# A change to a kernel

A Trainium2 kernel in raw Bass. Each change is traced through the code before it is run; then its result is given, and at the end why.

## The inputs

The reference program's inputs, by name, type and shape:

~~~text
x: float32 [3125, 128]
src: int32 [100000]
dst: int32 [100000]
edge_attr_64: float32 [100000, 64]
edge_type_16: int32 [100000]
L0_gnn_We1: float32 [320, 32]
L0_gnn_be1: float32 [32]
L0_gnn_We2: float32 [32, 128]
L0_gnn_be2: float32 [128]
L0_gnn_Wn1: float32 [256, 64]
L0_gnn_bn1: float32 [64]
L0_gnn_Wn2: float32 [64, 128]
L0_gnn_bn2: float32 [128]
L1_gnn_W: float32 [128, 128]
L1_gnn_a_src: float32 [4, 32]
L1_gnn_a_tgt: float32 [4, 32]
L2_gnn_W: float32 [128, 128]
L2_gnn_a_left: float32 [16, 8]
L2_gnn_a_right: float32 [16, 8]
L2_gnn_bias: float32 [128]
L3_gnn_bases: float32 [8, 128, 128]
L3_gnn_coefficients: float32 [16, 8]
L3_gnn_w_self: float32 [128, 128]
~~~

## The kernel

This version passes the check below. Parts that the changes do not touch are left out, as marked.

~~~python
import math
from contextlib import ExitStack
from itertools import chain
import concourse.bass as bass
from concourse import mybir
ALU = mybir.AluOpType
ACT = mybir.ActivationFunctionType
AX = mybir.AxisListType
F32 = mybir.dt.float32
I32 = mybir.dt.int32
BF16 = mybir.dt.bfloat16
SP, DVE, ACTE = mybir.EngineType.SP, mybir.EngineType.DVE, mybir.EngineType.Activation
F16 = mybir.dt.float16
P = 128
# ... lines 15 to 19 left out
D = 128
# ... lines 21 to 23 left out
TILES = 4
BLOCK = TILES * P
HALF_TILES = TILES // 2
HALF = HALF_TILES * P
N_HALVES = (N_EDGES + N_BINS * (HALF - 1)) // HALF
UNROLL = 16
GROUP = 8
WIDE = 2 * GROUP
# ... lines 32 to 34 left out
EDGE_D = 64
N_REL, N_BASES = 16, 8
HID1, HID2 = 32, 64
IN_D = EDGE_D + HID1
# ... lines 39 to 56 left out
    for _ in extra:
        pass
def pipeline(eng, stages, unroll=UNROLL):
# ... lines 60 to 67 left out
    with eng.Fori(head // unroll, N_BLOCKS // unroll) as i:
        for c in range(unroll):
            for lag, fn in stages:
                at = c - lag
                fn(i * unroll + at, i + at // unroll, at % unroll)
# ... lines 73 to 93 left out
    def sb(self, name, shape, dt=F32):
        return self.ctx.enter_context(self.nc.sbuf_tensor(f"{self.tag}_{name}", shape, dt))
# ... lines 96 to 104 left out
def constants(nc, g):
    with Core(nc, "con") as c:
# ... lines 107 to 109 left out
        def _(gp):
# ... lines 111 to 117 left out
            ch.do(gp.iota(g.iota[:], pattern=[[1, P]], base=1, channel_multiplier=0,
                          allow_small_or_imprecise_dtypes=True))
            ch.do(gp.iota(g.iota_blocks[:], pattern=[[1, N_HALVES]], base=0, channel_multiplier=0,
                          allow_small_or_imprecise_dtypes=True))
            ch.do(gp.iota(g.iota_p[:], pattern=[[0, 1]], base=0, channel_multiplier=1,
                          allow_small_or_imprecise_dtypes=True))
# ... lines 124 to 130 stand in the diff
        (g.be2[:], args["be2"].unsqueeze(1)),
        (g.w1[:], args["W1"]), (g.w2[:], args["W2"]),
        (g.a1[:, 0, :], args["a_src"].rearrange("h f -> (h f)").partition_broadcast(P)),
        (g.a1[:, 1, :], args["a_tgt"].rearrange("h f -> (h f)").partition_broadcast(P)),
        (g.a2[:, 0, :], args["a_left"].rearrange("c h -> (c h)").partition_broadcast(P)),
        (g.a2[:, 1, :], args["a_right"].rearrange("c h -> (c h)").partition_broadcast(P)),
# ... lines 137 to 139 left out
def first_weights(g, args):
    return [
        (g.w0[:, 0:HID1], args["We1"][0:D, :]), (g.w0[:, HID1:IN_D], args["Wn1"][0:D, :]),
        (g.w0[:, IN_D:P], args["We1"][D:2 * D, :]),
        (g.bias0[:, HID1:IN_D], args["bn1"].partition_broadcast(P)),
        (g.bias0[:, IN_D:P], args["be1"].partition_broadcast(P)),
# ... lines 146 to 149 left out
def bin_counts(v, sort, s_count, n):
    for a in range(N_BINS):
        if a >= len(sort.in_bin):
            v.wait_ge(s_count, n + a + 1 - len(sort.in_bin))
        v.tensor_scalar(sort.in_bin[a % len(sort.in_bin)], sort.bin_f[:], float(a), 0.0, ALU.is_equal, ALU.add,
                        accum_out=sort.counts[:, a:a + 1]).then_inc(s_count, 1)
        yield
def block_tables(v, ch, g, sort, turn, bins_i, bins_f, starts):
    s_row, s_col, s_past, s_tab = turn
    total = sort.p_total[:, 0:N_BINS]
    yield ch.do(v.tensor_single_scalar(sort.upto[:], total, float(HALF - 1), ALU.add))
    yield ch.do(v.tensor_copy(sort.blocks_i[:], sort.upto[:]))
    yield ch.do(v.tensor_single_scalar(sort.blocks_i[:], sort.blocks_i[:], HALF.bit_length() - 1,
# ... lines 163 to 165 left out
    ch.do(v.scalar_tensor_tensor(sort.step[:], sort.blocks[:], float(-HALF), total, ALU.mult, ALU.add))
# ... lines 167 to 181 left out
    yield v.scalar_tensor_tensor(starts[:], g.iota_blocks[:, 0:N_HALVES], float(HALF), sort.p_tab[:, 0:N_HALVES],
# ... lines 183 to 208 left out
        ins = v.tensor_single_scalar(p_i[:, bit:bit + 1], p_i[:, 0:1], bit, ALU.logical_shift_right)
# ... lines 210 to 222 left out
    for _ in range(SRC_AT - 4):
# ... lines 224 to 262 left out
def relation_weights(v, g, s_in, s_wall):
# ... lines 264 to 266 left out
    for r in range(0, N_REL, 4):
        wall = g.wall[:, r:r + 4, :]
        for b in range(N_BASES):
            ge(v, s_wall, n)
            v.tensor_tensor(g.part[:] if b else wall, g.bases[:, b, :].unsqueeze(1).broadcast_to(wide),
                            per_base[:, r:r + 4, b:b + 1].broadcast_to(wide), ALU.mult).then_inc(s_wall, 1)
            n += 1
            yield
            if b:
                v.wait_ge(s_wall, n)
                v.tensor_tensor(wall, wall, g.part[:], ALU.add).then_inc(s_wall, 1)
# ... lines 278 to 301 left out
        low, high, less, more = a[:, :, 0:step], a[:, :, size - 1:step - 1:-1], b[:, :, 0:step], b[:, :, step:size]
    else:
        a, b = (w.rearrange("p (n two s) -> p n two s", two=2, s=step) for w in (here, there))
        low, high, less, more = a[:, :, 0, :], a[:, :, 1, :], b[:, :, 0, :], b[:, :, 1, :]
# ... lines 306 to 377 left out
def positions(v, ch, sort, pos_i, s_mm, s_pick, s_pos):
# ... lines 379 to 383 left out
    for a in range(N_BINS):
        if a >= PICKS:
            v.wait_ge(s_pos, a - PICKS + 1)
        ch.do(v.tensor_single_scalar(sort.in_bin[0], sort.bin_f[:], float(a), ALU.is_equal))
        ch.do(v.tensor_tensor_scan(sort.rank[:], sort.in_bin[0], sort.in_bin[0], 0.0, ALU.add, ALU.max))
        ins = v.scalar_tensor_tensor(sort.pick[:, a % PICKS, :], sort.rank[:], sort.base[0:SORT_P, a:a + 1],
                                     sort.in_bin[0], ALU.add, ALU.mult)
# ... lines 391 to 402 left out
def as_blocks(rec_dram):
    return rec_dram.rearrange("(k p t) w -> p k (t w)", p=P, t=HALF_TILES)
def opening(nc, g, args, edges_dram, rec_d_dram):
    with Core(nc, "ord") as c:
# ... lines 407 to 411 left out
        sort.bin_f, hot = c.sb("bin_f", [SORT_P, SORT_J], BF16), c.sb("hot", [SORT_P, SORT_J])
# ... lines 413 to 430 left out
        ht, stage = c.sb("ht", [D, N_ROWS]), c.sb("stage", [P, N_BINS, HID1])
# ... lines 432 to 436 left out
        s_dst, s_src, s_next, s_z, s_v, s_cnt, s_mm, s_flag, s_recs, s_out, s_emp, s_em, s_done, s_sc, s_id, s_vu, \
            s_w0, s_upick, s_upos, s_node, s_back, s_aims, s_tidy, s_put, s_slot, s_mean, s_std, s_rstd, s_h, s_t, \
            s_tc, s_m, s_mc, s_row, s_count = (
                c.sem(n) for n in
                "dst src next z v cnt mm flag recs out emp em done sc id vu w0 upick upos node back aims tidy put "
# ... lines 442 to 448 left out
        def _(sp):
            first, loads = first_weights(g, args), weight_loads(g, args)
            sp.dma_start(dst_i[:], args["dst"].rearrange(by_edge, p=SORT_P)).then_inc(s_dst, 16)
# ... lines 452 to 457 left out
            sp.dma_start(next_i[0:SORT_P - 1, :],
                         args["dst"].rearrange(by_edge, p=SORT_P)[1:SORT_P, 0:1],
# ... lines 460 to 471 left out
            for n in (3, len(groups) - 1):
                bins = slice(0 if n == 3 else 16, groups[n][-1] + 1)
# ... lines 474 to 479 left out
            with sp.If(unsorted > 0):
                sp.wait_ge(s_emp, 2)
                sp.dma_start(as_blocks(rec_d_dram), g.rec_d[:].rearrange("p (k t) w -> p k (t w)", t=HALF_TILES)
                             ).then_inc(s_em, 16)
                sp.wait_ge(s_sc, 16 * SORT_J)
                for n in range(2):
                    blocks = slice(n * SORT_K * BLOCK, (n + 1) * SORT_K * BLOCK)
# ... lines 487 to 495 left out
        def _(act):
            act.wait_ge(s_dst, 16)
            act.copy(dst_f, dst_i[:]).then_inc(s_recs, 1)
            for n, bins in enumerate(chunks):
# ... lines 500 to 504 left out
                here = slice(bins[0], bins[-1] + 1)
# ... lines 506 to 516 left out
            for n in range(len(groups) + 1):
                if n < len(groups):
                    for a in groups[n]:
                        ins = act.activation(g.H[:, a, :], g.X[:, a, :], ACT.Relu, bias=g.std[:, a:a + 1],
# ... lines 521 to 524 left out
                    act.wait_ge(s_t, n)
                    act.copy(ht[:, bins[0] * P:(bins[-1] + 1) * P],
                             p_t[(n - 1) % 2][:, 0:len(bins) * P]).then_inc(s_tc, 1)
        @block.vector
        def _(v):
            ch = Chain(v, s_v)
# ... lines 531 to 536 stand in the diff
            for n, _ in enumerate(bin_counts(v, sort, s_count, 0)):
                if n == N_BINS - 6:
                    v.wait_ge(s_next, 16)
                    ch.do(v.tensor_copy(next_f[:], next_i[:]))
                    v.wait_ge(s_recs, 1)
                    v.tensor_tensor(hot[:, 0:SORT_J - 1], dst_f[:, 0:SORT_J - 1], dst_f[:, 1:SORT_J], ALU.is_gt)
                    ch.do(v.tensor_tensor(hot[:, SORT_J - 1:SORT_J], dst_f[:, SORT_J - 1:SORT_J], next_f[:], ALU.is_gt))
                    ch.do(v.tensor_reduce(down[:], hot[:], AX.X, ALU.max))
# ... lines 545 to 551 left out
            def keep_nodes(n):
                bins = groups[n]
                here, wide = slice(bins[0], bins[-1] + 1), [P, len(bins), IN_D]
                made = p_m[n % 3][:, 0:len(bins) * P].rearrange("p (a f) -> p a f", f=P)
                v.wait_ge(s_m, n + 1)
                v.tensor_copy(stage[:, here, :], made[:, :, 0:HID1])
                v.tensor_tensor(g.dst0[:, here, :], made[:, :, HID1:P],
                                g.bias0[:, HID1:P].unsqueeze(1).broadcast_to(wide), ALU.add).then_inc(s_mc, 1)
# ... lines 560 to 566 left out
            v.tensor_tensor(g.keep[:, 1:N_HALVES], bins_f[:, 1:N_HALVES], bins_f[:, 0:N_HALVES - 1], ALU.is_equal)
            v.tensor_scalar(g.node[:], bins_f[:], float(P), g.iota_p[:], ALU.mult, ALU.add)
            ch.do(v.tensor_single_scalar(sort.none[0:1, :], g.first[0:1, :], float(N_EDGES - HALF), ALU.min))
# ... lines 570 to 575 left out
            with v.If(unsorted > 0):
# ... lines 577 to 582 left out
                for n in range(2):
# ... lines 584 to 587 left out
                    by_node = sort_rows(v, s_u, slots_a.bitcast(F32), slots_b.bitcast(F32), HALF).bitcast(I32)
# ... lines 589 to 637 left out
        def _(gp):
            gp.iota(recs[:, :, 2], pattern=[[1, SORT_J]], base=0, channel_multiplier=SORT_J).then_inc(s_id, 1)
            gp.iota(recs[:, :, 3].bitcast(F32), pattern=[[1, SORT_J]], base=0, channel_multiplier=SORT_J,
                    allow_small_or_imprecise_dtypes=True).then_inc(s_id, 1)
            gp.memset(g.rec_d[:], 0).then_inc(s_emp, 1)
            gp.wait_ge(s_emp, 1)
            gp.memset(g.rec_d[:, :, 1:2].bitcast(F32), float(-2 * N_ROWS)).then_inc(s_emp, 1)
            gp.iota(g.words[:], pattern=[[1 << INDEX_BIT, WORDS]], base=0,
# ... lines 646 to 649 left out
            with gp.If(unsorted > 0):
                gp.wait_ge(s_done, 1)
                gp.wait_ge(s_em, 16)
                for j in range(SORT_J):
                    gp.indirect_dma_start(rec_d_dram, bass.IndirectOffsetOnAxis(pos_i[:, j:j + 1], axis=0),
                                          recs[:, j, :], None).then_inc(s_sc, 16)
                gp.iota(slot_no, pattern=[[1, BLOCK]], base=0, channel_multiplier=0).then_inc(s_slot, 1)
                gp.iota(row_base, pattern=[[0, 1]], base=0, channel_multiplier=BLOCK,
                        allow_small_or_imprecise_dtypes=True).then_inc(s_slot, 1)
                for n in range(2):
                    gp.wait_ge(s_tidy, n + 1)
                    for j in range(BLOCK):
                        gp.indirect_dma_start(tidy[:, j, :], None, rec_d_dram,
                                              bass.IndirectOffsetOnAxis(slots_a[:, j:j + 1], axis=0)).then_inc(s_put, 16)
TURNS_AT, SUMS_AT = 7, 10
def source_tables(v, ch, g, sort, turn, bins_f, first_s, s_cnt):
# ... lines 666 to 668 left out
    yield ch.do(v.tensor_single_scalar(sort.none[0:1, :], first_s[0:1, :], float(P * WORDS - HALF), ALU.min))
    yield ch.do(v.tensor_copy(g.start_s[:], sort.none[0:1, :]))
THREE = [range(a, min(a + 3, N_BINS)) for a in range(0, N_BINS, 3)]
def span(bins):
    return slice(bins[0], bins[-1] + 1)
# ... lines 674 to 742 left out
        mm = pe.transpose(p_t[n % len(p_t)][:, i * P:(i + 1) * P], g.H[:, a, :], g.ident[:])
# ... lines 744 to 748 left out
def attention_nodes(nc, g, layer, tables):
    heads = 4 if layer == 1 else 8
    f, wide = D // heads, D + 2 * heads
    with Core(nc, f"n{layer}") as c:
# ... lines 753 to 762 left out
        def _(v):
# ... lines 764 to 767 left out
            rows = g.a1 if layer == 1 else g.a2
# ... lines 769 to 823 left out
        def _(sp):
            if layer == 1:
                sp.wait_ge(s_one, 1)
            rows = tables.rearrange("(a n) f -> n a f", a=N_BINS)
            for n in range(2, len(THREE), 3):
                here = slice(THREE[n - 2][0], THREE[n][-1] + 1)
                sp.wait_ge(s_mc, n + 1)
                sp.dma_start(rows[:, here, :], whole[:, here, :]).then_inc(s_row, 16)
            sp.wait_ge(s_row, 48)
def relation_nodes(nc, g, tables):
    with Core(nc, "n3") as c:
# ... lines 835 to 850 left out
        def _(v):
# ... lines 852 to 861 left out
            for a in range(N_BINS):
                if a:
                    next(tables_s, None)
                for part in (0, 2, 4):
                    n = 5 * a + part
                    v.wait_ge(s_m, n + 1)
                    if part == 0:
                        v.tensor_tensor(g.X[:, a, :], g.X[:, a, :], p_m[n % banks][:, 0:D], ALU.add).then_inc(s_mc, 1)
                        continue
                    if part == 2 and a >= ring:
                        v.wait_ge(s_out[a % ring], 16 * (a // ring))
                    v.tensor_copy(stage[:, a % ring, (part - 1) * 512:part * 512], p_m[n % banks][:]).then_inc(s_mc, 1)
# ... lines 874 to 883 left out
        def _(act):
# ... lines 885 to 888 left out
            for a in range(N_BINS):
                for part in (1, 3):
                    n = 5 * a + part
                    act.wait_ge(s_m, n + 1)
                    if part == 1 and a >= ring:
                        act.wait_ge(s_out[a % ring], 16 * (a // ring))
                    act.copy(stage[:, a % ring, (part - 1) * 512:part * 512], p_m[n % banks][:]).then_inc(s_ma, 1)
# ... lines 896 to 903 left out
        def _(pe):
# ... lines 905 to 908 left out
            def out(a, part, w):
                n = 5 * a + part
# ... lines 911 to 932 left out
        def _(sp):
            rows = tables.rearrange("(a n r) f -> a n (r f)", a=N_BINS, n=P)
            for a in range(N_BINS):
                sp.wait_ge(s_mc, 3 * a + 3)
                sp.wait_ge(s_ma, 2 * a + 2)
                sp.dma_start(rows[a], stage[:, a % ring, :]).then_inc(s_out[a % ring], 16)
            for n in range(ring):
                sp.wait_ge(s_out[n], 16 * len(range(n, N_BINS, ring)))
def rec_f(rec, k):
    return rec[:, bass.ds(k * TILES, TILES), 1:2].bitcast(F32).broadcast_to([P, TILES, P])
# ... lines 943 to 947 left out
def halves_of(nc, engine, table, most):
    values = []
    def two(k, b):
        if b % AT_ONCE == 0:
            where = table[0:1, bass.ds(2 * k, 2 * AT_ONCE)]
# ... lines 953 to 957 left out
def tick(eng, sem):
    eng.sem_inc(sem, 1)
def gather_stages(act, gp, rec, words, index, rows, tables, s_ix, s_g, s_tick, s_free, ring=UNROLL):
    per = 16 * TILES * len(rows)
    def lay(k, q, b):
        ge(act, s_g[b], q * per)
        for n, w in enumerate(words):
            ins = act.copy(index[b][:, n, :], rec[:, bass.ds(k * TILES, TILES), w])
        ins.then_inc(s_ix, 1)
    def gather(k, q, b):
        ge(gp, s_free, k - (ring - 1))
        gp.wait_ge(s_ix, k + 1)
        tick(gp, s_tick)
        for n in range(len(rows)):
            for t in range(TILES):
                gp.indirect_dma_start(rows[n][b][:, t, :], None, tables[n],
                                      bass.IndirectOffsetOnAxis(index[b][:, n, t:t + 1], axis=0)).then_inc(s_g[b], 16)
    return lay, gather
def edge_mlp(nc, g, args, edge_attr, edges_dram, rec_d_dram):
    with Core(nc, "mlp") as c:
        hot = [c.sb(f"hot{b}", [P, TILES, P]) for b in range(RING)]
        index = [c.sb(f"index{b}", [P, 2, TILES], I32) for b in range(UNROLL)]
        row = [c.sb(f"row{b}", [P, TILES, IN_D]) for b in range(UNROLL)]
        aim = [c.sb(f"aim{b}", [P, BLOCK], I32) for b in range(UNROLL)]
# ... lines 982 to 988 stand in the diff
        less = c.sb("less", [P, D])
        own = [c.sb(f"own{b}", [P, TILES]) for b in range(2)]
        p_row, p_h1, p_h2, p_sum = (c.ps(n) for n in "row h1 h2 sum".split())
        p_em, p_nm = (c.ps(n, (P, 2 * BLOCK))[:].rearrange("p (h f) -> p h f", h=2)[:, :, 0:HALF]
                      for n in ("em", "nm"))
        s_g, s_tick = c.sems("g", UNROLL), c.sem("tick")
        (s_ix, s_init, s_hot, s_turn, s_turned, s_dst, s_h1, s_h1r, s_em, s_emr, s_h2, s_h2r, s_nm, s_nmr,
         s_sum, s_acc) = (c.sem(n) for n in
                          "ix init hot turn turned dst h1 h1r em emr h2 h2r nm nmr sum acc".split())
        s_e, s_r, s_aim = c.sems("e", UNROLL), c.sems("r", UNROLL), c.sems("aim", UNROLL)
        s_own, s_loc, s_hot_t, s_q, s_neg, s_ord, s_res, s_src = (
            c.sem(n) for n in "own loc hot_t q neg ord res src".split())
        g.source = [g.H[0:SORT_P].rearrange("p a f -> p (a f)")[:, n * SORT_J:(n + 1) * SORT_J].bitcast(I32) for n in range(4)]
        block = c.block()
        src_rows = [r[:, :, EDGE_D:IN_D] for r in row]
        io = (g.rec_d, (0, 2), index, (src_rows,), (g.tab0,), s_ix, s_g, s_tick, s_turn)
        @block.gpsimd
        def _(gp):
            gp.sem_inc(s_init, 1)
            unsorted = gp.value_load(g.unsorted[0:1, 0:1], min_val=0, max_val=1)
            def gather_edges(k, q, b):
                with gp.If(unsorted > 0):
                    for t in range(TILES):
                        gp.indirect_dma_start(row[b][:, t, 0:EDGE_D], None, edge_attr,
                                              bass.IndirectOffsetOnAxis(index[b][:, 1, t:t + 1], axis=0)
# ... lines 1014 to 1016 left out
        def _(sp):
            unsorted = sp.value_load(g.unsorted[0:1, 0:1], min_val=0, max_val=1)
            halves = halves_of(nc, SP, g.start, N_EDGES - HALF)
            def records_to(half):
                return g.rec_d[:, bass.ds(half * HALF_TILES, HALF_TILES), :].rearrange("p t w -> p (t w)")
            def load_run(k, q, b):
                ge(sp, s_turn, k - (UNROLL - 1))
                ge(sp, s_hot_t, k - (UNROLL - 1))
                tick(sp, s_tick)
                for h, start in halves(k, b):
                    edges, tiles = slice(h * HALF, (h + 1) * HALF), slice(h * HALF_TILES, (h + 1) * HALF_TILES)
                    sp.dma_start(records_to(2 * k + h),
                                 edges_dram[bass.ds(start, HALF), :].rearrange("(p t) w -> p (t w)", p=P)
                                 ).then_inc(s_r[b], 16)
                    sp.dma_start(aim[b][:, edges], args["dst"][bass.ds(start, HALF)].partition_broadcast(P)
                                 ).then_inc(s_aim[b], 16)
                    sp.dma_start(row[b][:, tiles, 0:EDGE_D],
                                 edge_attr[bass.ds(start, HALF), :].rearrange("(p t) f -> p t f", p=P)
                                 ).then_inc(s_e[b], 16 * HALF_TILES)
            def load_sorted(k, q, b):
                ge(sp, s_turn, k - (UNROLL - 1))
                ge(sp, s_hot_t, k - (UNROLL - 1))
                tick(sp, s_tick)
                for h in range(2):
                    edges = slice(h * HALF, (h + 1) * HALF)
                    sp.dma_start(records_to(2 * k + h), g.rec_b_dram[bass.ds((2 * k + h) * HALF, HALF), :].rearrange(
                        "(p t) w -> p (t w)", p=P)).then_inc(s_r[b], 16)
                    sp.dma_start(aim[b][:, edges], g.dst_d_dram[bass.ds((2 * k + h) * HALF, HALF)].partition_broadcast(P)
                                 ).then_inc(s_aim[b], 16)
            def load_source(k, q, b):
                if isinstance(k, int) and k == SRC_AT:
                    sp.wait_ge(s_res, 1)
                    for tile, key in zip(g.source, ("src", "dst", "type")):
# ... lines 1050 to 1054 left out
            tick(sp, s_tick)
        @block.scalar
        def _(act):
# ... lines 1058 to 1060 left out
                act.wait_ge(s_r[b], 32 * (q + 1))
                lay(k, q, b)
            def turned(k, q, b):
                act.wait_ge(s_turn, k + 1)
                ge(act, s_h1, k - 1)
                act.copy(row_t[b % 2][:], p_row[0:IN_D, :]).then_inc(s_turned, 1)
# ... lines 1067 to 1073 stand in the diff
                act.activation(em[b % 2][:].rearrange("p (h f) -> p h f", h=2), p_em, ACT.Relu,
                               bias=g.be2[:]).then_inc(s_emr, 1)
            def h2_relu(k, q, b):
                act.wait_ge(s_h2, k + 1)
                ge(act, s_nm, k - 1)
                act.activation(h2[b % 2][:], p_h2[:, 0:HALF], ACT.Relu).then_inc(s_h2r, 1)
            pipeline(act, [(0, lay_both), (3, turned), (5, h2_relu), (4, h1_relu), (4, em_relu)])
        @block.tensor
        def _(pe):
            pe.wait_ge(s_init, 2)
            def turn(k, q, b):
                ge(pe, s_turned, k)
                pe.wait_ge(s_e[b], 16 * TILES * (q + 1))
                pe.wait_ge(s_g[b], 16 * TILES * (q + 1))
                tick(pe, s_tick)
                for t in range(TILES):
                    mm = pe.transpose(p_row[0:IN_D, t * P:(t + 1) * P], row[b][:, t, :], g.ident[:])
# ... lines 1091 to 1104 stand in the diff
            def mm_h1(k, q, b):
# ... lines 1106 to 1131 stand in the diff
                ge(pe, s_nmr, k)
                pe.wait_ge(s_h2r, k + 1)
                tick(pe, s_tick)
                for t in range(2):
                    for n in range(2):
                        rows = slice(n * HID2, (n + 1) * HID2)
                        mm = pe.matmul(p_nm[:, n, t * P:(t + 1) * P], h2[b % 2][rows, t * P:(t + 1) * P],
                                       g.wn2[rows, :], start=True, stop=True)
                mm.then_inc(s_nm, 1)
            def mm_sum(k, q, b):
                ge(pe, s_acc, 2 * k)
                pe.wait_ge(s_hot, k + 1)
                pe.wait_ge(s_nmr, k + 1)
                for t in range(TILES):
                    mm = pe.matmul(half_sum(p_sum, t // HALF_TILES, D + 1), hot[b % RING][:, t, :], nm[b % 2][:, t, :],
                                   start=(t % HALF_TILES == 0), stop=(t % HALF_TILES == HALF_TILES - 1))
                mm.then_inc(s_sum, 1)
            pipeline(pe, [(1, turn), (3, mm_h2), (2, mm_h1), (4, mm_sum), (2, mm_em), (3, mm_nm), (2, mm_q)])
# ... lines 1150 to 1156 stand in the diff
            v.sem_inc(s_init, 1)
            v.wait_ge(s_init, 2)
            def localize(k, q, b):
                words = g.rec_d[:, bass.ds(k * TILES, TILES), :]
                target, edge = words[:, :, 1].bitcast(F32), words[:, :, 3].bitcast(F32)
                v.wait_ge(s_r[b], 32 * (q + 1))
                both = [P, 2, HALF_TILES]
                first, shift = (n[:, bass.ds(2 * k, 2)].unsqueeze(2).broadcast_to(both) for n in (g.first, g.shift))
# ... lines 1165 to 1170 left out
            def make_hot_t(k, q, b):
                v.wait_ge(s_aim[b], 32 * (q + 1))
                ge(v, s_q, k - (RING - 1))
                for h in range(2):
                    ins = aimed(v, g, hot_t[b % RING], aim[b], k, h)
                ins.then_inc(s_hot_t, 1)
# ... lines 1177 to 1184 stand in the diff
                tick(v, s_tick)
                for h, a in dst_bins(k, b):
                    ins = v.tensor_copy(dst[b % RING][:, h:h + 1, :], g.dst0[:, bass.ds(a, 1), :])
                ins.then_inc(s_dst, 1)
            def nm_relu(k, q, b):
                v.wait_ge(s_nm, k + 1)
                ge(v, s_sum, k - 1)
                v.tensor_tensor(nm[b % 2][:, :, 0:D].rearrange("p (h t) f -> p h t f", h=2),
                                p_nm.rearrange("p h (t f) -> p h t f", f=D),
                                less[:].unsqueeze(1).unsqueeze(1).broadcast_to([P, 2, TILES // 2, D]),
                                ALU.max).then_inc(s_nmr, 1)
            unrolled([(5, add_sum(nc, v, g, g.bin_d, p_sum, D + 1, 1, s_sum, s_acc, s_tick)), (4, nm_relu),
                      (0, localize), (0, make_hot_t), (0, bring_dst), (2, make_hot)],
                     source_words(v, g, s_ord, s_res, s_src), 4)
RING = 4
def half_sum(bank, h, width):
    return bank[:, h * HALF:h * HALF + width]
def aimed(v, g, hot_t, aim, k, h):
    edges = slice(h * HALF, (h + 1) * HALF)
    return v.tensor_scalar(hot_t[:, edges].rearrange("n (t p) -> n t p", p=P), aim[:, edges].rearrange(
        "n (p t) -> n t p", p=P), g.node[:, bass.ds(2 * k + h, 1)], None, ALU.is_equal)
def add_sum(nc, v, g, bin_of, p_sum, width, ring, s_sum, s_acc, s_tick):
    bins = halves_of(nc, DVE, bin_of, N_BINS - 1)
    def fn(k, q, b):
        bank = p_sum if ring == 1 else p_sum[b % ring]
        tick(v, s_tick)
        both = bins(k, b)
        v.wait_ge(s_sum, k + 1)
        for h, a in both:
            ge(v, s_acc, 2 * k + h)
            there = g.acc[:, bass.ds(a, 1), 0:width]
            v.tensor_tensor(there, there, half_sum(bank, h, width).unsqueeze(1), ALU.add).then_inc(s_acc, 1)
# ... lines 1217 to 1236 left out
def relation_sum(nc, g):
    with Core(nc, "rel") as c:
        hot = [c.sb(f"hot{b}", [P, TILES, P]) for b in range(UNROLL)]
# ... lines 1240 to 1243 left out
        row = [c.sb(f"row{b}", [P, TILES, D]) for b in range(UNROLL)]
        p_sum, p_iota = [c.ps(f"sum{b}") for b in range(2)], c.ps("iota")
        iota = p_iota[:, 0:P]
        s_g, s_word, s_tick = c.sems("g", UNROLL), c.sems("word", UNROLL), c.sem("tick")
        s_ix, s_hot, s_sum, s_acc, s_node, s_turn, s_loc, s_iota = (
            c.sem(n) for n in "ix hot sum acc node turn loc iota".split())
        block = c.block()
        io = (None, (0,), index, (row,), (g.tab3,), s_ix, s_g, s_tick, s_sum)
        @block.sync
        def _(sp):
            halves = halves_of(nc, SP, g.start_s, P * WORDS - HALF)
            def load(k, q, b):
                ge(sp, s_node, k - (UNROLL - 1))
                tick(sp, s_turn)
                for h, start in halves(k, b):
                    sp.dma_start(word[b][:, h * HALF_TILES:(h + 1) * HALF_TILES],
                                 g.words_dram[bass.ds(start, HALF)].rearrange("(p t) -> p t", p=P)
# ... lines 1261 to 1266 left out
        def _(pe):
            def mm_sum(k, q, b):
                ge(pe, s_acc, 2 * (k - 1))
                pe.wait_ge(s_hot, k + 1)
                pe.wait_ge(s_g[b], 16 * TILES * (q + 1))
                for t in range(TILES):
                    mm = pe.matmul(half_sum(p_sum[b % 2], t // HALF_TILES, D), hot[b][:, t, :], row[b][:, t, :],
                                   start=(t % HALF_TILES == 0), stop=(t % HALF_TILES == HALF_TILES - 1))
# ... lines 1275 to 1277 left out
        def _(v):
            v.tensor_copy(iota, g.iota[:]).then_inc(s_iota, 1)
            v.wait_ge(s_iota, 1)
            def decode(k, q, b):
# ... lines 1282 to 1285 left out
                ge(v, s_hot, k - 1)
                v.tensor_single_scalar(node_i[b % 2][:], word[b][:], KEY_BIT, ALU.logical_shift_right).then_inc(s_node, 1)
                v.wait_ge(s_node, k + 1)
                shift = g.shift_s[:, bass.ds(2 * k, 2)].unsqueeze(2).broadcast_to([P, 2, HALF_TILES])
                v.tensor_tensor(local[b % 2][:].rearrange("p (h t) -> p h t", h=2),
                                node_i[b % 2][:].rearrange("p (h t) -> p h t", h=2), shift, ALU.add).then_inc(s_loc, 1)
            def make_hot(k, q, b):
                ge(v, s_sum, k - (UNROLL - 1))
                v.wait_ge(s_loc, k + 1)
                v.tensor_tensor(hot[b][:], iota.unsqueeze(1).broadcast_to([P, TILES, P]),
                                local[b % 2][:].unsqueeze(2).broadcast_to([P, TILES, P]),
                                ALU.is_equal).then_inc(s_hot, 1)
            pipeline(v, [(0, decode), (0, make_hot), (UNROLL - 4, add_sum(nc, v, g, g.bin_s, p_sum, D, 2, s_sum, s_acc, s_tick))])
def softmax_sum(nc, g, args):
    H, f = 4, D // 4
    W = H * (f + 1)
    ROW = W + H
    LANES = GROUP * H
    cells = [P, GROUP, TILES, H]
    with Core(nc, "gat") as c:
        rows = c.sb("row", [P, WIDE, TILES, ROW])
        index = [c.sb(f"index{b}", [P, 1, TILES], I32) for b in range(WIDE)]
        aim = [c.sb(f"aim{b}", [P, BLOCK], I32) for b in range(RING)]
        hot_t = [c.sb(f"hot_t{b}", [P, BLOCK]) for b in range(RING)]
        hot = [c.sb(f"hot{b}", [P, TILES, P]) for b in range(4)]
# ... lines 1311 to 1316 left out
        same = lane[:, 5 * BLOCK:6 * BLOCK + 1]
        sums = c.sb("sums", [P, 2, 2 * GROUP, ROW])
# ... lines 1319 to 1327 left out
        s_g, s_aim, s_tick = c.sems("g", WIDE), c.sems("aim", RING), c.sem("tick")
        (s_ix, s_init, s_hot_t, s_tgt, s_t, s_low, s_fifth, s_e, s_loc, s_lane, s_laned, s_run, s_top, s_back, s_less,
         s_wgt, s_msg, s_hot, s_sum, s_kept, s_most, s_arg, s_fade, s_part, s_scaled, s_mul, s_acc, s_gap, s_shown) = (
            c.sem(n) for n in ("ix init hot_t tgt t low fifth e loc lane laned run top back less wgt msg hot sum kept "
                               "most arg fade part scaled mul acc gap shown").split())
# ... lines 1333 to 1350 left out
        def _(sp):
            unsorted = sp.value_load(g.unsorted[0:1, 0:1], min_val=0, max_val=1)
            halves = halves_of(nc, SP, g.start, N_EDGES - HALF)
            def aim_run(k, q, b):
                ge(sp, s_hot_t, k - (RING - 1))
                tick(sp, s_tick)
                for h, start in halves(k, b):
                    sp.dma_start(aim[b % RING][:, h * HALF:(h + 1) * HALF],
                                 args["dst"][bass.ds(start, HALF)].partition_broadcast(P)
                                 ).then_inc(s_aim[b % RING], 16)
            def aim_sorted(k, q, b):
                ge(sp, s_hot_t, k - (RING - 1))
                tick(sp, s_tick)
                sp.dma_start(aim[b % RING][:], g.dst_d_dram[bass.ds(k * BLOCK, BLOCK)].partition_broadcast(P)
                             ).then_inc(s_aim[b % RING], 32)
# ... lines 1366 to 1371 left out
        def _(act):
# ... lines 1373 to 1381 left out
            def bring_local(k, n, b, q):
# ... lines 1383 to 1385 left out
                act.copy(local[:, side(b)], here.unsqueeze(3).broadcast_to([P, TILES, GROUP, H])).then_inc(s_loc, 1)
# ... lines 1387 to 1407 left out
            def make_hot(k, q, b):
                act.wait_ge(s_gap, k + 1)
                ge(act, s_sum, k - 3)
                act.activation(hot[b % 4][:], gap[b % 2][:], ACT.Relu, scale=-1.0, bias=1.0).then_inc(s_hot, 1)
            def keep_sum(k, q, b):
                act.wait_ge(s_sum, k + 1)
                ge(act, s_acc, 2 * (k - (WIDE - 1)))
                at = b % GROUP * 2
                act.copy(sums[:, side(b), at:at + 2, :], p_sum[b % 2][:].rearrange("p (h w) -> p h w", h=2)[:, :, 0:ROW]).then_inc(s_kept, 1)
# ... lines 1417 to 1423 left out
        def _(pe):
            pe.wait_ge(s_init, 2)
            def take(k, q, b):
# ... lines 1427 to 1430 left out
                for t in range(TILES):
                    at = t * LANES + b % GROUP * H
# ... lines 1433 to 1445 left out
            def back(k, n, b, q):
                ge(pe, s_wgt, n)
                pe.wait_ge(s_top, n + 1)
                for side_at, lane_from in enumerate((lane_top, lane_mark)):
                    for t in range(TILES):
                        at = (side_at * TILES + t) * LANES
# ... lines 1452 to 1454 left out
            def mm_sum(k, q, b):
                ge(pe, s_kept, k - 1)
                pe.wait_ge(s_hot, k + 1)
# ... lines 1458 to 1464 left out
        def _(v):
# ... lines 1466 to 1471 left out
            def make_hot_t(k, q, b):
                v.wait_ge(s_aim[b % RING], 32 * (4 * q + b // RING + 1))
# ... lines 1474 to 1491 left out
            def tops(k, n, b, q):
# ... lines 1493 to 1495 left out
                v.tensor_tensor(joined[:, :, 1:HALF], far[:, :, 1:HALF], node[:, :, 0:HALF - 1],
                                ALU.is_equal).then_inc(s_run, 1)
# ... lines 1498 to 1510 left out
            def message(k, q, b):
                v.wait_ge(s_wgt, 2 * q + side(b) + 1)
                part = rows[:, b, :, 0:W].rearrange("p t (h f) -> p t h f", h=H)
# ... lines 1514 to 1531 left out
            def scale(k, n, b, q):
# ... lines 1533 to 1535 left out
                part = sums[:, side(b), :, 0:W].rearrange("p i (h f) -> p i h f", h=H)
                v.tensor_tensor(part, part, fade[:, side(b), 1].unsqueeze(3).broadcast_to([P, 2 * GROUP, H, f + 1]),
                                ALU.mult).then_inc(s_scaled, 1)
            bins = halves_of(nc, DVE, g.bin_d, N_BINS - 1)
            def add(k, q, b):
                tick(v, s_tick)
# ... lines 1542 to 1544 left out
                for h, a in both:
                    i, n = b % GROUP * 2 + h, 2 * k + h
                    ge(v, s_acc, n)
                    there = g.acc[:, bass.ds(a, 1), 0:W]
                    split = there.rearrange("p a (h f) -> p (a h) f", h=H)
                    v.tensor_tensor(kept.rearrange("p (h f) -> p h f", h=H), split,
                                    fade[:, side(b), 0, i].unsqueeze(2).broadcast_to([P, H, f + 1]),
                                    ALU.mult).then_inc(s_mul, 1)
                    v.wait_ge(s_mul, n + 1)
                    v.tensor_tensor(there, kept.unsqueeze(1), sums[:, side(b), i, 0:W].unsqueeze(1), ALU.add).then_inc(s_acc, 1)
# ... lines 1555 to 1557 left out
def attention_sum(nc, g, args):
    heads, f = 8, D // 8
    W, T = heads * (f + 1), heads
    with Core(nc, "att") as c:
        hot = [c.sb(f"hot{b}", [P, TILES, P]) for b in range(UNROLL)]
        index = [c.sb(f"index{b}", [P, 1, TILES], I32) for b in range(UNROLL)]
        row = [c.sb(f"row{b}", [P, TILES, heads, f + 1]) for b in range(UNROLL)]
        hot_t = [c.sb(f"hot_t{b}", [P, BLOCK]) for b in range(2)]
        tgt = [c.sb(f"tgt{b}", [P, 2, T]) for b in range(UNROLL)]
        val = [c.sb(f"val{b}", [P, TILES, heads]) for b in range(UNROLL)]
        p_hot = [c.ps(f"hot{b}") for b in range(2)]
        p_t = [c.ps(f"t{b}") for b in range(2)]
        p_sum = [c.ps(f"sum{b}") for b in range(2)]
        p_iota, p_wgt = c.ps("iota"), c.ps("wgt")
        iota, wgt = p_iota[:, 0:P], p_wgt[:, 0:TILES * heads].rearrange("p (t h) -> p t h", t=TILES)
        s_g, s_tick = c.sems("g", UNROLL), c.sem("tick")
        (s_ix, s_hot, s_turn, s_turned, s_tgt, s_t, s_read, s_val, s_wgt, s_msg, s_sum, s_acc) = (
            c.sem(n) for n in "ix hot turn turned tgt t read val wgt msg sum acc".split())
        s_mrg, s_out, s_swap, s_iota, s_in, s_wall = (c.sem(n) for n in "mrg out swap iota in wall".split())
        g.bases, g.coef = c.sb("bases", [D, N_BASES, D]), c.sb("coef", [P, N_REL * N_BASES])
        g.part = c.sb("part", [D, 4, D])
        block = c.block()
        flat = [r[:].rearrange("p t h f -> p t (h f)") for r in row]
        io = (g.rec_d, (0,), index, (flat,), (g.tab2,), s_ix, s_g, s_tick, s_sum)
# ... lines 1582 to 1591 left out
        def _(act):
            lay = gather_stages(act, None, *io)[0]
            bins = halves_of(nc, ACTE, g.bin_d, N_BINS - 1)
            def bring_tgt(k, q, b):
                ge(act, s_t, k - (UNROLL - 1))
                tick(act, s_tick)
                for h, a in bins(k, b):
                    ins = act.copy(tgt[b][:, h:h + 1, :], g.tgt[:, bass.ds(a, 1), 0:T])
                ins.then_inc(s_tgt, 1)
            def turned(k, q, b):
                act.wait_ge(s_turn, k + 1)
                ge(act, s_t, k - 1)
                act.copy(hot_t[b % 2][:], p_hot[b % 2][:]).then_inc(s_turned, 1)
# ... lines 1605 to 1610 left out
        def _(pe):
            def turn(k, q, b):
                ge(pe, s_turned, k - 1)
                pe.wait_ge(s_hot, k + 1)
                for t in range(TILES):
                    mm = pe.transpose(p_hot[b % 2][:, t * P:(t + 1) * P], hot[b][:, t, :], g.ident[:])
                mm.then_inc(s_turn, 1)
            def take(k, q, b):
# ... lines 1619 to 1621 left out
                for t in range(TILES):
                    mm = pe.matmul(p_t[b % 2][:, t * T:(t + 1) * T], hot_t[b % 2][:, t * P:(t + 1) * P],
                                   tgt[b][:, t // HALF_TILES, :], start=True, stop=True)
                mm.then_inc(s_t, 1)
            def mm_sum(k, q, b):
                ge(pe, s_acc, 2 * (k - 1))
                pe.wait_ge(s_msg, k + 1)
                for t in range(TILES):
                    mm = pe.matmul(half_sum(p_sum[b % 2], t // HALF_TILES, W), hot[b][:, t, :], flat[b][:, t, :],
                                   start=(t % HALF_TILES == 0), stop=(t % HALF_TILES == HALF_TILES - 1))
# ... lines 1632 to 1634 left out
        def _(v):
            v.tensor_copy(iota, g.iota[:]).then_inc(s_iota, 1)
            v.wait_ge(s_iota, 1)
            def make_hot(k, q, b):
                ge(v, s_sum, k - (UNROLL - 1))
                v.tensor_tensor(hot[b][:], iota.unsqueeze(1).broadcast_to([P, TILES, P]), rec_f(g.rec_d, k),
                                ALU.is_equal).then_inc(s_hot, 1)
# ... lines 1642 to 1650 left out
            def message(k, q, b):
                v.wait_ge(s_wgt, k + 1)
                v.tensor_copy(row[b][:, :, :, f], wgt)
                for t in range(TILES):
                    ins = v.tensor_tensor(row[b][:, t, :, 0:f], row[b][:, t, :, 0:f],
                                          wgt[:, t, :].unsqueeze(2).broadcast_to([P, heads, f]), ALU.mult)
                ins.then_inc(s_msg, 1)
            unrolled([(0, make_hot), (3, score), (4, message),
                      (6, add_sum(nc, v, g, g.bin_d, p_sum, W, 2, s_sum, s_acc, s_tick))],
                     chain(merged_rows(v, g, s_mrg, s_swap), relation_weights(v, g, s_in, s_wall)), UNROLL)
def graph_layers(nc, args, out):
    g = Shared()
    with ExitStack() as ctx:
        def sb(name, shape, dt=F32):
            return ctx.enter_context(nc.sbuf_tensor(name, shape, dt))
        def dram(name, shape, dt=F32):
            return nc.dram_tensor(name, shape, dt).ap()
        g.ident, g.ones, g.earlier = sb("ident", [P, P]), sb("ones", [P, P]), sb("earlier", [P, P])
        g.iota, g.iota_blocks = sb("iota", [P, P]), sb("iota_blocks", [P, N_HALVES])
        g.rec_d = sb("rec_d", [P, N_POS // P, DW], I32)
# ... lines 1671 to 1677 left out
        g.iota_p, g.node, g.keep = sb("iota_p", [P, 1]), sb("node", [P, N_HALVES]), sb("keep", [P, N_HALVES])
        g.dst_d_dram, g.rec_b_dram = dram("dst_d_dram", [N_POS], I32), dram("rec_b_dram", [N_POS, DW], I32)
        g.start, g.unsorted = sb("start", [1, N_HALVES], I32), sb("unsorted", [1, 1], I32)
        g.first, g.shift = sb("first", [P, N_HALVES]), sb("shift", [P, N_HALVES])
        g.wall = sb("wall", [D, N_REL, D])
        edges_dram = dram("edges_dram", [N_EDGES, DW], I32)
# ... lines 1684 to 1690 stand in the diff
        constants(nc, g)
        g.p_i, g.counts = sb("p_i", [P, LEVELS], I32), sb("counts_s", [SORT_P, N_BINS])
        g.H, g.TMP = sb("H", [P, N_BINS, D]), sb("TMP", [P, N_BINS, D])
        g.mu, g.var, g.std = (sb(n, [P, N_BINS]) for n in ("mu", "var", "std"))
        g.acc = sb("acc", [P, N_BINS, 136])
        g.den, g.tgt = sb("den", [P, N_BINS, 8]), sb("tgt", [P, N_BINS, 8])
        g.dst0 = g.TMP[:, :, 0:IN_D]
# ... lines 1698 to 1708 left out
_INS = {
    "x": "x", "src": "src", "dst": "dst", "edge_attr": "edge_attr_64", "type": "edge_type_16",
    "We1": "L0_gnn_We1", "be1": "L0_gnn_be1", "We2": "L0_gnn_We2", "be2": "L0_gnn_be2",
# ... lines 1712 to 1722 left out
    arrays, args = {}, {}
# ... lines 1724 to 1726 left out
        args[short] = nc.dram_tensor(f"in_{name}", a.shape, _mybir.dt.from_np(a.dtype), kind="ExternalInput").ap()
# ... lines 1728 to 1731 left out
~~~

## The check

Each version is built for the chip and then run in the instruction-level simulator with its race detector on. The run must end, and the outputs must be finite and agree with the reference within bounds. A version can fail by a data race, a semaphore race, a deadlock, NaN or inf, wrong values, a read of memory that it has not written, or a refusal by the build. The simulator fills memory that was never written with NaN and refuses most reads of bytes that still belong to an earlier tile.

## Change 1, to the kernel above

~~~diff
--- before.py
+++ after.py
@@ -124,7 +124,8 @@
 def weight_loads(g, args):
     return [
         (g.we1_row[0:EDGE_D, :], args["We1"][2 * D:2 * D + EDGE_D, :]),
-        (g.we2[0:HID1, :], args["We2"]), (g.we2[HID2:HID2 + HID1, :], args["We2"]),
+        (g.we2[0:HID1, 0, :], args["We2"]), (g.we2[HID1:HID2, 1, :], args["We2"]),
+        (g.we2[HID2:IN_D, 0, :], args["We2"]), (g.we2[IN_D:P, 1, :], args["We2"]),
         (g.wn1_msg[:], args["Wn1"][D:2 * D, :]),
         (g.wn2[0:HID2, :], args["Wn2"]), (g.wn2[HID2:P, :], args["Wn2"]),
         (g.bn2[:], args["bn2"].partition_broadcast(P)),
@@ -531,6 +532,8 @@
             v.memset(next_i[:], N_NODES).then_inc(s_z, 1)
             v.memset(g.X[:, FULL, :], 0.0).then_inc(s_z, 1)
             v.memset(eps[:], EPS)
+            for at in range(0, P, HID1):
+                v.memset(g.we2[at:at + HID1, 1 - at // HID1 % 2, :], 0.0)
             v.tensor_copy(g.we1_row[EDGE_D:IN_D, :], g.ident[EDGE_D:IN_D, EDGE_D:IN_D]).then_inc(s_z, 1)
             v.wait_ge(s_dst, 16)
             bin_numbers(v, ch, sort, dst_i)
@@ -982,7 +985,7 @@
         hot_t = [c.sb(f"hot_t{b}", [P, BLOCK]) for b in range(RING)]
         dst = [c.sb(f"dst{b}", [P, 2, IN_D]) for b in range(RING)]
         row_t = [c.sb(f"row_t{b}", [IN_D, BLOCK]) for b in range(2)]
-        h1 = [c.sb(f"h1{b}", [IN_D, HALF]) for b in range(2)]
+        h1 = [c.sb(f"h1{b}", [P, P]) for b in range(2)]
         em = [c.sb(f"em{b}", [P, BLOCK]) for b in range(2)]
         h2 = [c.sb(f"h2{b}", [P, HALF]) for b in range(2)]
         nm = [c.sb(f"nm{b}", [P, TILES, D + 1]) for b in range(2)]
@@ -1067,7 +1070,7 @@
             def h1_relu(k, q, b):
                 act.wait_ge(s_h1, k + 1)
                 ge(act, s_em, k - 1)
-                act.activation(h1[b % 2][:], p_h1[0:IN_D, 0:HALF], ACT.Relu).then_inc(s_h1r, 1)
+                act.activation(h1[b % 2][:], p_h1[:, 0:P], ACT.Relu).then_inc(s_h1r, 1)
             def em_relu(k, q, b):
                 act.wait_ge(s_em, k + 1)
                 ge(act, s_h2, k - 1)
@@ -1091,14 +1094,15 @@
                 mm.then_inc(s_turn, 1)
             def sides(b):
                 edges = (slice(0, HALF), slice(HALF, BLOCK))
-                return [(n, edges[n], p_h1[n * HID2:n * HID2 + HID1, 0:HALF],
-                         p_h2[n * HID2:(n + 1) * HID2, 0:HALF]) for n in range(2)]
+                return [(n, edges[n], p_h2[n * HID2:(n + 1) * HID2, 0:HALF]) for n in range(2)]
+            def quarters():
+                return [(t, slice(t * P, (t + 1) * P), slice(t * HID1, (t + 1) * HID1)) for t in (0, 2, 1, 3)]
             def mm_q(k, q, b):
                 ge(pe, s_h2r, k)
                 pe.wait_ge(s_hot_t, k + 1)
                 pe.wait_ge(s_dst, k + 1)
                 tick(pe, s_tick)
-                for n, edges, to_h1, to_h2 in sides(b):
+                for n, edges, to_h2 in sides(b):
                     mm = pe.matmul(to_h2, dst[b % RING][:, n, 0:HID2], hot_t[b % RING][:, edges],
                                    start=True, stop=False)
                 mm.then_inc(s_q, 1)
@@ -1106,26 +1110,28 @@
                 ge(pe, s_h1r, k)
                 pe.wait_ge(s_hot_t, k + 1)
                 pe.wait_ge(s_dst, k + 1)
-                for n, edges, to_h1, to_h2 in sides(b):
-                    pe.matmul(to_h1, dst[b % RING][:, n, HID2:IN_D], hot_t[b % RING][:, edges], start=True, stop=False)
+                for t, edges, rows in quarters():
+                    pe.matmul(p_h1[rows, 0:P], dst[b % RING][:, t // HALF_TILES, HID2:IN_D], hot_t[b % RING][:, edges],
+                              start=True, stop=False)
                 pe.wait_ge(s_turned, k + 1)
                 tick(pe, s_tick)
-                for n, edges, to_h1, to_h2 in sides(b):
-                    mm = pe.matmul(to_h1, g.we1_row[:], row_t[b % 2][:, edges], start=False, stop=True)
+                for t, edges, rows in quarters():
+                    mm = pe.matmul(p_h1[rows, 0:P], g.we1_row[:], row_t[b % 2][:, edges], start=False, stop=True)
                 mm.then_inc(s_h1, 1)
             def mm_em(k, q, b):
                 ge(pe, s_emr, k)
                 pe.wait_ge(s_h1r, k + 1)
                 tick(pe, s_tick)
-                for n in range(2):
-                    rows = slice(n * HID2, n * HID2 + HID1)
-                    mm = pe.matmul(p_em[:, n, :], g.we2[rows, :], h1[b % 2][rows, :],
+                for t, edges, _ in quarters():
+                    n, part = t // HALF_TILES, t % HALF_TILES
+                    rows = slice(n * HID2, (n + 1) * HID2)
+                    mm = pe.matmul(p_em[:, n, part * P:(part + 1) * P], g.we2[rows, part, :], h1[b % 2][rows, :],
                                    start=True, stop=True)
                 mm.then_inc(s_em, 1)
             def mm_h2(k, q, b):
                 pe.wait_ge(s_emr, k + 1)
                 tick(pe, s_tick)
-                for n, edges, to_h1, to_h2 in sides(b):
+                for n, edges, to_h2 in sides(b):
                     mm = pe.matmul(to_h2, g.wn1_msg[:], em[b % 2][:, edges], start=False, stop=True)
                 mm.then_inc(s_h2, 1)
             def mm_nm(k, q, b):
@@ -1150,7 +1156,6 @@
         @block.vector
         def _(v):
             ch = Chain(v, s_neg)
-            v.memset(p_h1[:], 0.0)
             for b in range(2):
                 v.memset(nm[b][:, :, D:D + 1], 1.0)
             ch.do(v.tensor_single_scalar(less[:], g.bn2[:], -1.0, ALU.mult))
@@ -1177,8 +1182,11 @@
             def make_hot(k, q, b):
                 v.wait_ge(s_loc, k + 1)
                 ge(v, s_sum, k - (RING - 1))
-                v.tensor_tensor(hot[b % RING][:], g.iota[:].unsqueeze(1).broadcast_to([P, TILES, P]),
-                                rec_f(g.rec_d, k), ALU.is_equal).then_inc(s_hot, 1)
+                tick(v, s_tick)
+                for t in range(TILES):
+                    ins = v.tensor_scalar(hot[b % RING][:, t, :], g.iota[:],
+                                          g.rec_d[:, bass.ds(k * TILES + t, 1), 1].bitcast(F32), None, ALU.is_equal)
+                ins.then_inc(s_hot, 1)
             dst_bins = halves_of(nc, DVE, g.bin_d, N_BINS - 1)
             def bring_dst(k, q, b):
                 ge(v, s_q, k - (RING - 1))
@@ -1684,7 +1692,7 @@
         g.X = sb("X", [P, N_BINS, D])
         g.w0 = sb("w0", [D, P])
         g.we1_row = sb("we1_row", [IN_D, HID1])
-        g.we2, g.wn1_msg = sb("we2", [IN_D, D]), sb("wn1_msg", [D, 64])
+        g.we2, g.wn1_msg = sb("we2", [P, 2, D]), sb("wn1_msg", [D, 64])
         g.wn2, g.bn2, g.be2, g.bias0 = sb("wn2", [P, D]), sb("bn2", [P, D]), sb("be2", [P, 1]), sb("bias0", [P, P])
         g.w1, g.w2, g.w_self = sb("w1", [D, D]), sb("w2", [D, D]), sb("w_self", [D, D])
         g.a1, g.a2, g.bias2 = sb("a1", [P, 2, D]), sb("a2", [P, 2, D]), sb("bias2", [P, D])
~~~

### Trace

1. The hunks, in order.
 - `weight_loads`: two loads into `g.we2` become four, into a tile that now has a middle dimension of 2.
 - Opening, vector: four memsets of `g.we2` slices.
 - `edge_mlp`: `h1` goes from `[IN_D, HALF]` to `[P, P]`.
 - `h1_relu`: it reads `p_h1[:, 0:P]`.
 - `sides` loses its h1 slice; `quarters` is added; `mm_q` and `mm_h2` only unpack one item fewer.
 - `mm_h1`: four column strips of 32 partitions in the `p_h1` bank.
 - `mm_em`: four matmuls into `p_em`, K=64.
 - Vector: the `p_h1` memset is removed.
 - `make_hot`: one `tensor_tensor` becomes a tick and four `tensor_scalar`.
 - `g.we2` is `[P, 2, D]`.

2. Is every byte of `g.we2` written exactly once? HID1=32, HID2=64, IN_D=96. The loads write (partitions, plane) 0:32/0, 32:64/1, 64:96/0, 96:128/1. The memset index `1 - at // HID1 % 2` parses as 1-((at//32)%2), which gives 1, 0, 1, 0 for at=0, 32, 64, 96. So the zeros go to 0:32/1, 32:64/0, 64:96/1, 96:128/0. The two sets are disjoint and together cover 128 x 2 x 128, so the DMA and DVE writes never touch a common byte.

3. Do these writes land before `mm_em` reads them? The memsets carry no increment, but the next `v.tensor_copy(g.we1_row...` does `.then_inc(s_z, 1)`. VectorE is a strict FIFO as the Trainium skill states in its PSUM page, and the reader lives in a later Core. `g.eps`-style setup beside it (`v.memset(eps[:], EPS)`) has the same form, but what orders this one is the later increment and the end of the opening block. The SP wait over `weight_loads` is in lines left out; whether it counts by the list's length is not shown. Each source slice `args["We2"]` is 32 x 128, matching each destination.

4. `mm_h1` by hand. `quarters()` yields t=0, 2, 1, 3 with edges 0:128, 256:384, 128:256, 384:512 and rows 0:32, 64:96, 32:64, 96:128. First pass: lhsT `dst[...][:, t // HALF_TILES, HID2:IN_D]` is [128,32] with side 0, 1, 0, 1; rhs is [128,128]; output is [32,128]. Side t//2 agrees with edges t*128, since each half is 256 edges. Second pass: `g.we1_row[:]` [96,32] with `row_t[:, edges]` [96,128], `start=False`.

5. Do four open groups in one bank clear one another? Each start clears the bank over the 32-partition quadrants it writes. The quadrants are 0, 2, 1, 3, one per group, so the second pass accumulates onto its own bits. The skill's PSUM page says groups in different quadrants of one bank are independent. Both passes start at row 0, so no two row tiles meet in the bank.

6. Is an output starting at partition 96 legal? The old code used 0 and 64 only. The Trainium skill's TensorE page puts column tiles at 0/32/64/96, with the output's start partition picking the column, and gives a 4 x 4 packing that includes column 96. Its "quadrant 3" warning is attached to an `xbus_sel` setting, not to this output rule. A stricter builder check is not shown; the stated rule admits it.

7. Removing the memset: formerly rows 32:64 of `p_h1` were read by the relu and never written by a matmul. Now `h1_relu` reads 128 partitions x 0:128, and the four strips write all of it on every trip, k=0 included. The memset carried no increment; `s_init` still receives one from gpsimd and one from vector, so `pe.wait_ge(s_init, 2)` is met.

8. Reuse of `p_h1` and `h1`. At k=0 no guard is needed. At k=5 PE has `ge(pe, s_h1r, 5)`, so relu 4 has read the bank; ACT waits `s_h1` >= 6 and `s_em` >= 4, so `mm_em` 3, the last reader of `h1[1]`, is complete. Each increment sits on the last matmul, and matmuls complete in program order. The last trip obeys the same counts.

9. `mm_em` by hand. t=0: n=0, part=0, rows 0:64, output `p_em[:, 0, 0:128]`. t=2: n=1, part=0, rows 64:128, `p_em[:, 1, 0:128]`. t=1: n=0, part=1, columns 128:256. t=3: n=1, part=1. For t=1, `we2[0:64, 1]` is zero on 0:32 and We2 on 32:64; `h1[32:64]` holds quarter 1. The zero rows multiply finite relu values. So columns 128:256 of half 0 receive edges 128:256, the layout `em_relu` and `mm_h2` expect.

10. Do two row tiles write one bank there? `p_em` comes from a (P, 1024) tile split h=2, so each n has its own 2 KiB bank. Row tile 0 writes only bank n=0 and row tile 64 only bank n=1. The second start in a bank clears bits, not the finished data. `s_emr` >= k guards reuse.

11. `make_hot`: the scalar `g.rec_d[:, bass.ds(k * TILES + t, 1), 1].bitcast(F32)` is [P,1] fp32, the word that `rec_f` reads at tile k*4+t. `g.iota` is [P,128] and the output `hot[b % RING][:, t, :]` is [P,128]. At k=5 the tiles are 20..23, the same four as before. `aimed` passes a dynamic [P,1] scalar in the same argument order.

12. Could the pointer scalar be read stale? The skill's VectorE page warns that a per-partition scalar written just before is read stale without a semaphore. Here `v.wait_ge(s_loc, k + 1)` precedes the tick and the four reads, and it gates the sequencer. The increment itself is in the left-out part of `localize`, whose product the old read took under that same wait.

13. The increment is on the fourth op only; VectorE is strict FIFO, so `s_hot` >= k+1 covers all four. WAR on `hot`: `ge(v, s_sum, k - 3)` means `mm_sum` k-4 has finished with that slot. No printed line waits on `s_tick`, so the extra tick alters no wait.

14. Space: `we2` grows 512 B per partition everywhere; the two `h1` tiles shrink by 512 B each inside `edge_mlp`. The total cannot be formed.

15. Forecast: no fault was found. The riskiest new access is the `p_h1[96:128, 0:P]` strip with four groups open in one bank, closed by `slice(t * HID1, (t + 1) * HID1)` giving each group its own quadrant. Remaining doubt rests on a builder check for base 96, and on the unseen load wait. A pass is expected.

Verdict before the run: it passes the check (chance of passing: 73 in 100).

### Result

The version passed the check. It also gave the right result on a Trainium2 chip.

## Why change 1 passed

A near version failed with a data race:

~~~text
PsumBankConflict: PSUM bank conflict (core 0): PE WRITE(mlp_ps_em) and the earlier PE WRITE(mlp_ps_em) both use PSUM bank 4, partitions 0-31, and nothing orders them: the earlier instruction is PE instruction #72 and engine PE is only synchronized with PE instructions through #71. PSUM collision: two Tensor Engine matmuls from different row tiles (stationary operands at SBUF partitions 0 and 32, tiling mode 32x128) write the same PSUM bank quadrant (partitions 0-127 and 0-127) without ordering. The PE array runs different row tiles of one tiling mode concurrently; on trn2 this is NRT error 1004 (PSUM_COLLISION) at 4 or more fp32 columns per matmul and silently wrong sums at 1-2 columns.
[cut]
~~~

From that version to this one:

~~~diff
--- before.py
+++ after.py
@@ -125,6 +125,6 @@
     return [
         (g.we1_row[0:EDGE_D, :], args["We1"][2 * D:2 * D + EDGE_D, :]),
-        (g.we2[0:HID1, :], args["We2"]), (g.we2[HID1:HID2, :], args["We2"]),
-        (g.we2[HID2:IN_D, :], args["We2"]), (g.we2[IN_D:P, :], args["We2"]),
+        (g.we2[0:HID1, 0, :], args["We2"]), (g.we2[HID1:HID2, 1, :], args["We2"]),
+        (g.we2[HID2:IN_D, 0, :], args["We2"]), (g.we2[IN_D:P, 1, :], args["We2"]),
         (g.wn1_msg[:], args["Wn1"][D:2 * D, :]),
         (g.wn2[0:HID2, :], args["Wn2"]), (g.wn2[HID2:P, :], args["Wn2"]),
@@ -533,4 +533,6 @@
             v.memset(g.X[:, FULL, :], 0.0).then_inc(s_z, 1)
             v.memset(eps[:], EPS)
+            for at in range(0, P, HID1):
+                v.memset(g.we2[at:at + HID1, 1 - at // HID1 % 2, :], 0.0)
             v.tensor_copy(g.we1_row[EDGE_D:IN_D, :], g.ident[EDGE_D:IN_D, EDGE_D:IN_D]).then_inc(s_z, 1)
             v.wait_ge(s_dst, 16)
@@ -1121,7 +1123,9 @@
                 pe.wait_ge(s_h1r, k + 1)
                 tick(pe, s_tick)
-                for t, edges, rows in quarters():
-                    mm = pe.matmul(p_em[:, t // HALF_TILES, t % HALF_TILES * P:(t % HALF_TILES + 1) * P], g.we2[rows, :],
-                                   h1[b % 2][rows, :], start=True, stop=True)
+                for t, edges, _ in quarters():
+                    n, part = t // HALF_TILES, t % HALF_TILES
+                    rows = slice(n * HID2, (n + 1) * HID2)
+                    mm = pe.matmul(p_em[:, n, part * P:(part + 1) * P], g.we2[rows, part, :], h1[b % 2][rows, :],
+                                   start=True, stop=True)
                 mm.then_inc(s_em, 1)
             def mm_h2(k, q, b):
@@ -1689,5 +1693,5 @@
         g.w0 = sb("w0", [D, P])
         g.we1_row = sb("we1_row", [IN_D, HID1])
-        g.we2, g.wn1_msg = sb("we2", [P, D]), sb("wn1_msg", [D, 64])
+        g.we2, g.wn1_msg = sb("we2", [P, 2, D]), sb("wn1_msg", [D, 64])
         g.wn2, g.bn2, g.be2, g.bias0 = sb("wn2", [P, D]), sb("bn2", [P, D]), sb("be2", [P, 1]), sb("bias0", [P, P])
         g.w1, g.w2, g.w_self = sb("w1", [D, D]), sb("w2", [D, D]), sb("w_self", [D, D])
~~~

The place most likely to break is `mm_em`. Its quarters now stand at partitions 0, 32, 64 and 96 of `h1`, and two quarters of one half write the same bank: t=0 and t=1 both write `p_em[:, 0, ...]`, t=2 and t=3 both write `p_em[:, 1, ...]`.

The near version took 32-row operands, `g.we2[rows, :]` and `h1[b % 2][rows, :]`, with `rows` from `quarters()`. The message names the outcome: stationary operands at partitions 0 and 32, tiling mode 32x128, unordered writes to bank 4. By `quarters()`, the operands that start at partitions 0 and 32 are those of t=0 and t=1.

Here `rows = slice(n * HID2, (n + 1) * HID2)` depends on n alone. Both quarters of a half start at the same row, 0 or 64, so each bank meets one row tile, and the two row tiles write different banks. The 64 rows contain a neighbouring quarter, which the zero half of `g.we2[rows, part, :]` cancels; the memset `v.memset(g.we2[at:at + HID1, 1 - at // HID1 % 2, :], 0.0)` supplies those zeros.

The deciding rule, that different row tiles of one tiling mode may not write one PSUM bank quadrant unordered, is in the message and in the Trainium skill's PSUM page. The chip run of this version was right; no chip run of the near version is shown.

The trace in hindsight. Step 10 decided it: "Row tile 0 writes only bank n=0 and row tile 64 only bank n=1", which matches the lines the near version lacks. Step 9 gave the zero planes their purpose, and step 2's disjoint cover is right on recount.

Step 3 is false in one phrase: "`g.eps`-style setup". The printed name is `eps`, with no `g.`. 

Steps 3, 12 and 14 rested on left-out lines: the wait over `weight_loads`, the `s_loc` increment and the space total. The result settles the first two for the simulator and shows that the build finds space. It also settles step 6's doubt, an output at partition 96, in both the simulator and the chip run.

To carry over. When a matmul is split into pieces with smaller row groups, list for each PSUM bank the start partition of every stationary operand writing it: unordered writes of one tiling mode to one bank quadrant must share a row tile, and rows added to achieve that need zero weights where they hold other data, as a neighbouring quarter here.
